# Four-strip partition layout for the state-space states: host parameter order, masks, phase, decay and angle tables, and the state matmuls and their scaling

A Trainium2 kernel in raw Bass, reviewed for correctness before it was run.

## The reference

~~~python
import numpy as np
import jax
import jax.numpy as jnp
def _softmax(x, axis=-1):
    return jax.nn.softmax(x, axis=axis)
def _gelu(x):
    return jax.nn.gelu(x, approximate=True)
def _silu(x):
    return jax.nn.silu(x)
def _sigmoid(x):
    return jax.nn.sigmoid(x)
def _layernorm(x, axis=-1, eps=1e-05):
    m = jnp.mean(x, axis=axis, keepdims=True)
    v = jnp.var(x, axis=axis, keepdims=True)
    return (x - m) / jnp.sqrt(v + eps)
def _scatter_add(tgt, idx, src, axis=0):
    return tgt.at[idx].add(src)
def _segment_sum(src, seg, n):
    return jax.ops.segment_sum(src, seg, n)
kernel_name = 'mk_seq_postln_d1_jaxref_r8_41af75'
def setup_inputs(seed: int=0):
    np.random.seed(seed)
    _w = jnp.asarray
    def _L0_attn_setup():
        import jax, jax.numpy as jnp
        import numpy as np
        from jax import lax
        H = 256
        N = 8
        B, L, D_MODEL = (4, 512, 128)
        D_CONV = 4
        def _s4d_kernel(log_dt, log_A_real, A_imag, C_re, C_im, L):
            dt = jnp.exp(log_dt)
            A = -jnp.exp(log_A_real) + 1j * A_imag
            C = C_re + 1j * C_im
            dtA = dt[:, None] * A
            Ct = C * (jnp.exp(dtA) - 1.0) / A
            t = jnp.arange(L, dtype=jnp.float32)
            vand = jnp.exp(dtA[:, :, None] * t)
            return 2.0 * jnp.einsum('hn,hnl->hl', Ct, vand).real
        key = jax.random.key(seed)
        ks = jax.random.split(key, 10)
        hidden_states = jax.random.normal(ks[0], (B, L, D_MODEL), dtype=jnp.float32)
        W_in = jax.random.normal(ks[1], (2 * H, D_MODEL), dtype=jnp.float32) / np.sqrt(D_MODEL)
        conv_w = jax.random.normal(ks[2], (H, D_CONV), dtype=jnp.float32) / np.sqrt(D_CONV)
        conv_b = jax.random.normal(ks[3], (H,), dtype=jnp.float32) * 0.1
        u = jax.random.uniform(ks[4], (H,), dtype=jnp.float32)
        log_dt = jnp.log(0.001) + u * (jnp.log(0.1) - jnp.log(0.001))
        log_A_real = jnp.log(0.5 * jnp.ones((H, N), dtype=jnp.float32))
        A_imag = jnp.pi * jnp.broadcast_to(jnp.arange(N, dtype=jnp.float32), (H, N)).copy()
        C_re = jax.random.normal(ks[5], (H, N), dtype=jnp.float32)
        C_im = jax.random.normal(ks[6], (H, N), dtype=jnp.float32)
        D = jnp.ones((H,), dtype=jnp.float32)
        W_out = jax.random.normal(ks[7], (D_MODEL, H), dtype=jnp.float32) / np.sqrt(H)
        return dict(hidden_states=hidden_states, W_in=W_in, conv_w=conv_w, conv_b=conv_b, log_dt=log_dt, log_A_real=log_A_real, A_imag=A_imag, C_re=C_re, C_im=C_im, D=D, W_out=W_out)
    _L0_attn_in = _L0_attn_setup()
    def _L0_ffn_setup():
        import jax, jax.numpy as jnp
        import numpy as np
        D_MODEL = 128
        D_FF = 512
        NUM_EXPERTS = 8
        key = jax.random.key(seed)
        ks = jax.random.split(key, 8)
        scale_in = 1.0 / np.sqrt(D_MODEL)
        scale_ff = 1.0 / np.sqrt(D_FF)
        x = jax.random.normal(ks[0], (4, 256, D_MODEL), dtype=jnp.float32)
        gate_w = jax.random.uniform(ks[1], (NUM_EXPERTS, D_MODEL), jnp.float32, -scale_in, scale_in)
        gate_b = jax.random.uniform(ks[2], (NUM_EXPERTS,), jnp.float32, -scale_in, scale_in)
        expert_bias = jnp.zeros((NUM_EXPERTS,), dtype=jnp.float32)
        w1 = jax.random.uniform(ks[3], (NUM_EXPERTS, D_MODEL, D_FF), jnp.float32, -scale_in, scale_in)
        b1 = jax.random.uniform(ks[4], (NUM_EXPERTS, D_FF), jnp.float32, -scale_in, scale_in)
        w2 = jax.random.uniform(ks[5], (NUM_EXPERTS, D_FF, D_MODEL), jnp.float32, -scale_ff, scale_ff)
        b2 = jax.random.uniform(ks[6], (NUM_EXPERTS, D_MODEL), jnp.float32, -scale_ff, scale_ff)
        return {'x': x, 'gate_w': gate_w, 'gate_b': gate_b, 'expert_bias': expert_bias, 'w1': w1, 'b1': b1, 'w2': w2, 'b2': b2}
    _L0_ffn_in = _L0_ffn_setup()
    _d = {'L0_attn_hidden_states': _L0_attn_in['hidden_states'], 'L0_attn_W_in': _L0_attn_in['W_in'], 'L0_attn_conv_w': _L0_attn_in['conv_w'], 'L0_attn_conv_b': _L0_attn_in['conv_b'], 'L0_attn_log_dt': _L0_attn_in['log_dt'], 'L0_attn_log_A_real': _L0_attn_in['log_A_real'], 'L0_attn_A_imag': _L0_attn_in['A_imag'], 'L0_attn_C_re': _L0_attn_in['C_re'], 'L0_attn_C_im': _L0_attn_in['C_im'], 'L0_attn_D': _L0_attn_in['D'], 'L0_attn_W_out': _L0_attn_in['W_out'], 'L0_ffn_gate_w': _L0_ffn_in['gate_w'], 'L0_ffn_gate_b': _L0_ffn_in['gate_b'], 'L0_ffn_expert_bias': _L0_ffn_in['expert_bias'], 'L0_ffn_w1': _L0_ffn_in['w1'], 'L0_ffn_b1': _L0_ffn_in['b1'], 'L0_ffn_w2': _L0_ffn_in['w2'], 'L0_ffn_b2': _L0_ffn_in['b2']}
    _x0 = _d['L0_attn_hidden_states']
    _d['L0_attn_hidden_states'] = jax.random.normal(jax.random.fold_in(jax.random.key(seed), 1), (8, 512, 128), dtype=_x0.dtype)
    del _x0
    return _d
def reference(L0_attn_hidden_states, L0_attn_W_in, L0_attn_conv_w, L0_attn_conv_b, L0_attn_log_dt, L0_attn_log_A_real, L0_attn_A_imag, L0_attn_C_re, L0_attn_C_im, L0_attn_D, L0_attn_W_out, L0_ffn_gate_w, L0_ffn_gate_b, L0_ffn_expert_bias, L0_ffn_w1, L0_ffn_b1, L0_ffn_w2, L0_ffn_b2):
    def _L0_attn_ref(hidden_states, W_in, conv_w, conv_b, log_dt, log_A_real, A_imag, C_re, C_im, D, W_out):
        import jax, jax.numpy as jnp
        import numpy as np
        from jax import lax
        H = 256
        N = 8
        B, L, D_MODEL = (4, 512, 128)
        D_CONV = 4
        def _s4d_kernel(log_dt, log_A_real, A_imag, C_re, C_im, L):
            dt = jnp.exp(log_dt)
            A = -jnp.exp(log_A_real) + 1j * A_imag
            C = C_re + 1j * C_im
            dtA = dt[:, None] * A
            Ct = C * (jnp.exp(dtA) - 1.0) / A
            t = jnp.arange(L, dtype=jnp.float32)
            vand = jnp.exp(dtA[:, :, None] * t)
            return 2.0 * jnp.einsum('hn,hnl->hl', Ct, vand).real
        B, L, _ = hidden_states.shape
        xz = jnp.einsum('bld,ed->bel', hidden_states, W_in)
        x, z = jnp.split(xz, 2, axis=1)
        w = conv_w.shape[-1]
        xp = jnp.pad(x, ((0, 0), (0, 0), (w - 1, 0)))
        x = lax.conv_general_dilated(xp, conv_w[:, None, :], (1,), 'VALID', dimension_numbers=('NCH', 'OIH', 'NCH'), feature_group_count=x.shape[1])
        x = jax.nn.silu(x + conv_b[None, :, None])
        k = _s4d_kernel(log_dt, log_A_real, A_imag, C_re, C_im, L)
        n = 2 * L
        y = jnp.fft.irfft(jnp.fft.rfft(x, n=n) * jnp.fft.rfft(k, n=n), n=n)[..., :L]
        y = y + x * D[None, :, None]
        y = y * jax.nn.silu(z)
        return jnp.einsum('bhl,dh->bld', y, W_out)
    def _L0_ffn_ref(x, gate_w, gate_b, expert_bias, w1, b1, w2, b2):
        import jax, jax.numpy as jnp
        import numpy as np
        D_MODEL = 128
        D_FF = 512
        NUM_EXPERTS = 8
        gate_logits = jnp.einsum('bsd,ed->bse', x, gate_w) + gate_b + expert_bias
        top_idx = jnp.argmax(gate_logits, axis=-1)
        out = jnp.zeros_like(x)
        for e in range(NUM_EXPERTS):
            mask = (top_idx == e)[..., None].astype(x.dtype)
            h = jax.nn.relu(jnp.einsum('bsd,df->bsf', x, w1[e]) + b1[e])
            y = jnp.einsum('bsf,fd->bsd', h, w2[e]) + b2[e]
            out = out + mask * y
        return out
    x = L0_attn_hidden_states
    x = _layernorm(x + _L0_attn_ref(x, L0_attn_W_in, L0_attn_conv_w, L0_attn_conv_b, L0_attn_log_dt, L0_attn_log_A_real, L0_attn_A_imag, L0_attn_C_re, L0_attn_C_im, L0_attn_D, L0_attn_W_out), axis=-1)
    x = _layernorm(x + _L0_ffn_ref(x, L0_ffn_gate_w, L0_ffn_gate_b, L0_ffn_expert_bias, L0_ffn_w1, L0_ffn_b1, L0_ffn_w2, L0_ffn_b2), axis=-1)
    return x
_drawn_inputs = setup_inputs
def setup_inputs(seed=0):
    import zlib
    import numpy as np
    out = dict(_drawn_inputs(seed))
    spreads = {'L0_attn_log_A_real': (-0.6931471824645996, 0.2),
     'L0_attn_D': (1.0, 0.2),
     'L0_ffn_expert_bias': (0.0, 0.1)}
    factors = {'L0_ffn_b1': 2.802}
    for name, (base, spread) in spreads.items():
        noise = np.random.default_rng([zlib.crc32(name.encode()), seed]).standard_normal(out[name].shape)
        drawn = base * np.exp(spread * noise) if base else spread * noise
        out[name] = jnp.asarray(drawn.astype(out[name].dtype))
    for name, factor in factors.items():
        out[name] = (out[name] * factor).astype(out[name].dtype)
    return out
~~~

## The kernel before

This version passed the check below.

Parts that the change does not touch are left out, as marked.

~~~python
import math
from contextlib import ExitStack
import numpy as np
import concourse.bass as bass
from concourse import mybir
F32 = mybir.dt.float32
I32 = mybir.dt.int32
U32 = mybir.dt.uint32
ALU = mybir.AluOpType
ACT = mybir.ActivationFunctionType
AX = mybir.AxisListType
P = 128
BATCH, SEQ, DM = 8, 512, 128
CHAN, STATES, TAPS = 256, 8, 4
EXPERTS, DFF = 8, 512
TOKENS = BATCH * SEQ
CHUNK = P
CHUNKS = SEQ // CHUNK
TILES = TOKENS // P
PAIRS = TILES // 2
GH = 8
GROUPS = CHAN // GH
LAGS = CHUNKS - 1
SCOLS = LAGS * BATCH
KLEN = CHUNK + 1
KROW = 2 * CHUNK
BLOCKS = TILES + EXPERTS - 1
REGION = TOKENS + P
EMPTY_ROW = EXPERTS // 2 * REGION
SLOT_ROWS = EMPTY_ROW + P
FILL_ROWS = 7
FILL_TURNS = SLOT_ROWS // P // FILL_ROWS
FILLS = (5, 5, 5, 4)
KINDS = EXPERTS + 1
MANY = 1000.0
QUADS = TILES // 4
ROW = DM + 4
TOKEN_COL = DM
NO_TOKEN = 1 << 17
FCH = DFF // P
EPS = 1e-5
MAGIC = float(1.5 * 2 ** 23)
TWO_PI = 6.2831850
QUARTER = float(math.pi / 2)
TURN = float(1.0 / (2.0 * math.pi))
T_SLOTS = 8
LAG_ORDER = (3, 1, 2)
X_BANKS, Z_BANKS = (0, 1, 4, 5), (2, 3, 6, 7)
A_BATCH = 4
XPAD = TAPS - 1
EARLY = 14
ROWS_RING, OUT_RING, STAGE_RING, DEEP = 12, 8, 4, 4
X1_RING = 8
def wait_past(engine, semaphore, count):
    if not isinstance(count, int) or count > 0:
        engine.wait_ge(semaphore, count)
def wait_apart(engine, semaphore, count):
    if not isinstance(count, int) or count > 0:
        engine.wait_ge(semaphore, count)
        engine.nop(nofuse=True)
def build(nc, hidden_t, w_in_t, conv_w, conv_b, states, d_skip, w_out, gate_w_t,
          gate_b, expert_bias, w1, b1, w2, b2, out):
    kext = nc.dram_tensor("kernel_rows", [CHAN, KROW], F32).ap()
    rows_dram = nc.dram_tensor("decay_and_turns", [2, GH * STATES * GROUPS], F32).ap()
    toeplitz = bass.AP(kext.tensor, 0, [[1, P], [KROW, CHAN], [1, CHUNK]])
    slots_dram = nc.dram_tensor("dispatched_rows", [SLOT_ROWS, ROW], F32).ap()
    out_rows = out.rearrange("b l d -> (b l) d")
    ctx = ExitStack()
    with ctx:
        def sb(name, shape, dt=F32):
            return ctx.enter_context(nc.sbuf_tensor(name, shape, dt))
        def sem(name):
            return ctx.enter_context(nc.semaphore(name))
        banks = ctx.enter_context(nc.psum_tensor("banks", [P, 8 * 512], F32))
        bank = [banks[:, i * 512:(i + 1) * 512] for i in range(8)]
        def backwards(i, at, count):
            return bass.AP(banks[:, :].tensor, i * 512 + at, [[8 * 512, P], [CHUNK, count], [-1, CHUNK]])
        X = sb("X", [P, CHAN, TILES])
        Z = sb("Z", [P, CHAN, TILES])
        BR = sb("BR", [P, 3 * 4096])
        CR = sb("CR", [P, GROUPS * KLEN])
        TR = sb("TR", [P, T_SLOTS * GH * CHUNK])
        RE = sb("RE", [P, 4096 + 3840])
        RW, EN = RE[:, 0:4096], RE[:, 4096:]
        Btab = BR[:, :].rearrange("p (m r n g) -> p m r n g", m=3, r=2, g=GROUPS)
        Ctab = CR[:, :].rearrange("p (g j) -> p g j", g=GROUPS)
        turnsC = BR[:, 0:GROUPS * KLEN].rearrange("p (g j) -> p g j", g=GROUPS)
        wholeC = BR[:, GROUPS * KLEN:GROUPS * KLEN + 16 * KLEN].rearrange("p (g j) -> p g j", g=16)
        Tring = TR[:, :].rearrange("p (s h u) -> p s h u", s=T_SLOTS, h=GH)
        Sel = TR[:, 0:1024].rearrange("p (g c) -> p g c", g=GROUPS)
        decay_row = RW[:, 0:2048]
        turns_row = RW[:, 2048:4096]
        decay = RE[:, 0:3 * 2048].rearrange("p (m c) -> p m c", m=LAGS)
        XT = sb("XT", [P, A_BATCH, XPAD + SEQ])
# ... lines 95 to 97 left out
        BC = Wx[:, :, :].rearrange("p t c -> p (t c)").rearrange("p (k m c) -> p k m c", k=2, m=4)
        V = Win[:, 0:2 * GH * SCOLS].rearrange("p (k h c) -> p k h c", k=2, h=GH)
# ... lines 100 to 115 left out
        LATE = 2048 + 384
# ... lines 117 to 123 left out
        XG = EN[:, 2816:3328].rearrange("p (k h t) -> p k h t", k=2, h=GH)
        YT = EN[:, 3328:3840].rearrange("p (k c) -> p k c", k=2)
        GT = RW[:, 0:2048].rearrange("p (s k c) -> p s k c", s=2, k=4)
# ... lines 127 to 132 left out
        LG = EN[:, 3712:3744].rearrange("p (k e) -> p k e", k=4)
        first = EN[:, 3744:3776].rearrange("p (k e) -> p k e", k=4)
        top = EN[:, 3776:3784].rearrange("p (i k) -> p i k", i=2)
        def late(at, shape, dt=F32):
            view = CR[:, LATE + 768 + at:LATE + 768 + at + shape]
            return view if dt == F32 else view.bitcast(dt)
# ... lines 139 to 153 left out
        OH = EN[:, 0:64].rearrange("p (s k e) -> p s k e", s=2, e=EXPERTS)
# ... lines 155 to 161 left out
        XS = rows_home[:, 0:ROWS_RING * ROW].rearrange("p (s c) -> p s c", s=ROWS_RING)
        F = rows_home[:, 2048:2048 + OUT_RING * DM].rearrange("p (s c) -> p s c", s=OUT_RING)
        stage_home = Z[:, :, :].rearrange("p t c -> p (t c)")
        WS = stage_home[:, 0:STAGE_RING * DFF].rearrange("p (s c) -> p s c", s=STAGE_RING)
        HT = stage_home[:, 2048:2048 + DEEP * DFF].rearrange("p (s c) -> p s c", s=DEEP)
# ... lines 167 to 269 left out
        LOG_DT, LOG_A, A_IM, C_RE, C_IM = range(5)
        (DT, EA, AR, AI, TURNS, TH, EM1, ER, CM1, WR, WI, T1, T2, PP, QQ, AXX, AYY, MX, RAT, PHI, AMP, DEN, T3,
         T4) = range(24)
        def block_of(step, behind):
            n = step - behind
            return n if 0 <= n < BLOCKS else None
        def table_values(engine, which, n, last):
            return nc.values_load_multi_w_load_instructions(
                which[0:1, n:n + 4], engines=[engine.engine], min_val=0, max_val=last,
                skip_runtime_bounds_check_because="the table is counted on the chip and clamped to its range")[1]
        def projected(slot, k):
            at = (k % 2) * (DM + EXPERTS)
            return bank[2 + slot * 2 + k // 2][:, at:at + DM + EXPERTS]
        def all_projected(slot, first_col, cols):
            pair = banks[:, (2 + slot * 2) * 512:(4 + slot * 2) * 512].rearrange("p (b c) -> p b c", b=2)
            return pair[:, :, 0:2 * (DM + EXPERTS)].rearrange("p b (k c) -> p b k c", k=2)[:, :, :, first_col:first_col + cols]
# ... lines 286 to 299 left out
        def _(sp):
            sp.dma_start(prm[:, :, :], states).then_inc(s_params, 16)
            sp.dma_start(cw_row[:, :], conv_w.rearrange("t c -> (t c)").unsqueeze(0)).then_inc(s_cw, 16)
            for b in range(2, A_BATCH):
                load_batch(sp, b)
            sp.dma_start(cbias[:, :], conv_b.to_broadcast([P, CHAN])).then_inc(s_cb, 16)
            sp.dma_start(dskip[:, :], d_skip).then_inc(s_late, 16)
            sp.dma_start(gwT[:, :], gate_w_t).then_inc(s_late, 16)
            sp.dma_start(gbias[:, 0, :], gate_b.to_broadcast([P, EXPERTS])).then_inc(s_late, 16)
            sp.dma_start(gbias[:, 1, :], expert_bias.to_broadcast([P, EXPERTS])).then_inc(s_late, 16)
            sp.wait_ge(s_dec, 2)
            sp.dma_start(rows_dram[0, :].rearrange("(n g) -> n g", g=GROUPS), sm[0:64, AR, :]).then_inc(s_rows, 16)
            sp.dma_start(rows_dram[1, :].rearrange("(n g) -> n g", g=GROUPS), sm[0:64, TURNS, :]).then_inc(s_rows, 16)
            sp.wait_ge(s_rows, 32)
            sp.dma_start(decay_row, rows_dram[0:1, :].to_broadcast([P, 2048])).then_inc(s_rowl, 16)
            sp.dma_start(turns_row, rows_dram[1:2, :].to_broadcast([P, 2048])).then_inc(s_rowl, 16)
            sp.wait_ge(s_empty, 1)
            rows_of = slots_dram.rearrange("(p n) c -> p (n c)", p=P).rearrange("p (t q) -> p t q", t=FILL_TURNS)
            filled = 0
            for b in range(A_BATCH, BATCH):
                turns = FILLS[b - A_BATCH]
                sp.wait_ge(s_a, (b - A_BATCH) * 2 + 2)
                load_batch(sp, b)
                sp.dma_start(rows_of[:, filled:filled + turns, :],
                             empties.unsqueeze(1).to_broadcast([P, turns, FILL_ROWS * ROW])).then_inc(s_fill, 16)
                filled += turns
            sp.wait_ge(s_kx, 3)
# ... lines 327 to 329 left out
            def load_toeplitz(r, k):
                group = r * T_SLOTS + k
                if not isinstance(r, int):
                    sp.wait_ge(s_tm, group - (T_SLOTS - 1))
                sp.dma_start(Tring[:, k, :, :], toeplitz[:, bass.ds(group * GH, GH), :]).then_inc(s_t[k], 16)
            for k in range(T_SLOTS):
                load_toeplitz(0, k)
            sp.wait_ge(s_xb, PAIRS)
            sp.dma_start(w_out_d, w_out).then_inc(s_wo, 16)
            with sp.Fori(1, GROUPS // T_SLOTS) as r:
                for k in range(T_SLOTS):
                    load_toeplitz(r, k)
            sp.wait_ge(s_y, GROUPS)
            sp.dma_start(B1, b1).then_inc(s_b1, 16)
            sp.dma_start(W2.rearrange("p e q -> p (e q)"), w2).then_inc(s_ew, 16)
            sp.dma_start(B2.rearrange("p e d -> p (e d)"), b2.to_broadcast([P, EXPERTS * DM])).then_inc(s_ew, 16)
            for n in range(QUADS - A_BATCH):
                sp.wait_ge(s_o, n * 4 + 4)
                load_batch(sp, n)
            last_row = EMPTY_ROW
            def load_slots(n, row):
                slot, turn = n % ROWS_RING, n // ROWS_RING
                if turn:
                    old = n - ROWS_RING
                    sp.wait_ge(s_out[old % OUT_RING], (old // OUT_RING + 1) * 16)
                sp.dma_start(XS[:, slot, :], slots_dram[bass.ds(row, P), :]).then_inc(s_xs[slot], 16)
            sp.wait_ge(s_be2, 1)
            sp.wait_ge(s_first, 1)
# ... lines 358 to 371 left out
        def _(pool):
            nc.gpsimd.memset(XT[:, :, 0:XPAD], 0.0).then_inc(s_pad, 1)
            nc.gpsimd.iota(jrow[:, :], [[1, KLEN]], base=0, channel_multiplier=0, allow_small_or_imprecise_dtypes=True)
            nc.gpsimd.iota(tau[:, :], [[CHUNK, LAGS]], base=CHUNK - 1, channel_multiplier=-1,
                           allow_small_or_imprecise_dtypes=True)\
              .then_inc(s_pad, 1)
            nc.gpsimd.memset(mask16[:, :], 1.0).then_inc(s_pstep, 1)
            nc.gpsimd.memset(empties, 0.0).then_inc(s_pstep, 1)
            pool.wait_ge(s_pstep, 2)
            nc.gpsimd.memset(empties.rearrange("p (n c) -> p n c", c=ROW)[:, :, TOKEN_COL].bitcast(U32), NO_TOKEN)\
              .then_inc(s_empty, 1)
            nc.gpsimd.affine_select(out=mask16[:, :], in_=mask16[:, :], compare_op=ALU.is_ge, fill=0.0, base=0,
                                    pattern=[[-GH, 2 * GH]], channel_multiplier=1).then_inc(s_pstep, 1)
            pool.wait_ge(s_pstep, 3)
            nc.gpsimd.affine_select(out=mask16[:, :], in_=mask16[:, :], compare_op=ALU.is_ge, fill=0.0, base=GH - 1,
                                    pattern=[[GH, 2 * GH]], channel_multiplier=-1).then_inc(s_pstep, 1)
            pool.wait_ge(s_pstep, 4)
            nc.gpsimd.tensor_tensor(mask8[:, :], mask16[:, 0:GH], mask16[:, GH:2 * GH], ALU.add).then_inc(s_const, 1)
            nc.gpsimd.memset(Sel, 0.0).then_inc(s_sel0, 1)
            nc.gpsimd.memset(Kx[:, :, :], 0.0).then_inc(s_const, 1)
            nc.gpsimd.memset(ident[:, :], 1.0)
            nc.gpsimd.memset(epscol[:, :], EPS)
            nc.gpsimd.memset(quarter[:, :], QUARTER).then_inc(s_pstep, 1)
            pool.wait_ge(s_pstep, 5)
            nc.gpsimd.affine_select(out=ident[:, :], in_=ident[:, :], compare_op=ALU.is_equal, fill=0.0, base=0,
                                    pattern=[[-1, P]], channel_multiplier=1).then_inc(s_const, 1)
            def group_tables(r, k):
                g = r * 2 + k
                wait_apart(pool, s_s, g - 1)
                one = bass.ds(g, 1)
                falls = decay.rearrange("p m (n g) -> p m n g", g=GROUPS)[:, :, :, one].rearrange("p m n g -> p m (n g)")
                nc.gpsimd.tensor_tensor(
                    BC[:, k, 0:LAGS, :].rearrange("p m (r n) -> p m r n", r=2),
                    Btab[:, :, :, :, one].rearrange("p m r n g -> p m r (n g)"),
                    falls.unsqueeze(2).to_broadcast([P, LAGS, 2, GH * STATES]), ALU.mult).then_inc(s_bc, 1)
            pool.wait_ge(s_c, 2)
            nc.gpsimd.memset(ones, 1.0)
            nc.gpsimd.iota(erow, [[-1, EXPERTS]], base=EXPERTS, channel_multiplier=0, allow_small_or_imprecise_dtypes=True)
            def up_or_down(view, first_up, step_up, first_down, step_down):
                pairs = view.rearrange("p (q r) -> p r q", r=2)
                for r, at, step in ((0, first_up, step_up), (1, first_down, step_down)):
                    nc.gpsimd.iota(pairs[:, r, :], [[step, EXPERTS // 2]], base=at, channel_multiplier=0,
                                   allow_small_or_imprecise_dtypes=True)
            up_or_down(ebase, 0, REGION, 1 - REGION, -REGION)
# ... lines 416 to 426 left out
            pool.wait_ge(s_a, PAIRS)
            nc.gpsimd.memset(before, 1.0).then_inc(s_cconst, 1)
            pool.wait_ge(s_cconst, 1)
            nc.gpsimd.affine_select(out=before, in_=before, compare_op=ALU.is_gt, fill=0.0, base=0, pattern=[[1, P]],
                                    channel_multiplier=-1).then_inc(s_cconst, 1)
            pool.wait_ge(s_bs, LAGS * 2)
            pool.wait_ge(s_be, LAGS)
            for k in range(2):
                group_tables(0, k)
# ... lines 436 to 438 left out
            def dispatch(s):
                at = quad_of(s, 0)
                if at:
# ... lines 442 to 447 left out
                    for k in range(4):
                        pool.indirect_dma_start(slots_dram, bass.IndirectOffsetOnAxis(pos[:, batch, k:k + 1], 0),
                                                X1[:, batch, k, :], None).then_inc(s_sc[batch], 16)
            pool.wait_ge(s_yc, GROUPS)
            nc.gpsimd.memset(cnt[:, 1, EXPERTS:], MANY)
            nc.gpsimd.memset(x1_tokens[:, :, TOKEN_COL + 1:], 0.0)
# ... lines 454 to 464 left out
        def _(act):
# ... lines 466 to 469 left out
            nc.scalar.activation(sm[:, DT, :], prm[:, LOG_DT, :], ACT.Exp)
            nc.scalar.activation(sm[:, EA, :], prm[:, LOG_A, :], ACT.Exp).then_inc(s_exp1, 1)
            act.wait_ge(s_dec, 1)
            nc.scalar.activation(sm[:, TH, :], sm[:, AR, :], ACT.Tanh, scale=0.5).then_inc(s_tanh, 1)
            act.wait_ge(s_ang, 1)
            nc.scalar.activation(smt[:, :, :], smt[:, :, :], ACT.Sin, scale=TWO_PI).then_inc(s_sin1, 1)
            def c_decay(groups):
                for g in groups:
                    last = nc.scalar.activation(Ctab[:, g, :], jrow[:, :], ACT.Exp, scale=sm[:, AR, g:g + 1])
                last.then_inc(s_ce, 1)
            act.wait_ge(s_pad, 2)
            c_decay(range(EARLY))
            act.wait_ge(s_rat, 1)
            nc.scalar.activation(sm[:, PHI, :], sm[:, RAT, :], ACT.Arctan).then_inc(s_atan, 1)
            nc.scalar.activation(sm[:, T4, :], sm[:, T3, :], ACT.Sqrt).then_inc(s_hyp, 1)
            def keep_z(i, k):
                n = i * 4 + k
                act.wait_ge(s_a, n + 1)
                nc.scalar.activation(z_pairs[:, :, k % 2, :, bass.ds(i * 2 + k // 2, 1)].rearrange("p c j b -> p j (c b)"),
                                     bank[Z_BANKS[k]][:, :].rearrange("p (j c) -> p j c", j=2), ACT.Copy).then_inc(s_z, 1)
            def state_sines(i):
                for q, scale, bias in ((1, TWO_PI, 0.0), (0, -TWO_PI, quarter[:, :])):
                    rows = Btab[:, LAG_ORDER[i] - 1, q, :, :].rearrange("p n g -> p (n g)")
                    act.wait_ge(s_bt, i * 2 + 2)
                    nc.scalar.activation(rows, rows, ACT.Sin, scale=scale, bias=bias).then_inc(s_bs, 1)
            def state_decay(lag):
                nc.scalar.activation(decay[:, lag, :], decay_row, ACT.Exp, scale=tau[:, lag:lag + 1]).then_inc(s_be, 1)
            def c_sines(half):
                part = turnsC[:, half * 16:half * 16 + 16, :].rearrange("p g j -> p (g j)")
                act.wait_ge(s_ct, half + 1)
                nc.scalar.activation(part, part, ACT.Sin, scale=TWO_PI).then_inc(s_cs, 1)
            def c_turns(half):
                act.wait_ge(s_phi, 1)
                for g in range(half * 16, half * 16 + 16):
                    last = nc.scalar.activation(turnsC[:, g, :], jrow[:, :], ACT.Identity, scale=sm[:, TURNS, g:g + 1],
                                                bias=sm[:, PHI, g:g + 1])
                last.then_inc(s_cl, 1)
            keep_z(0, 0)
            act.wait_ge(s_rowl, 32)
            state_decay(2)
            c_turns(0)
# ... lines 511 to 515 left out
            keep_z(1, 0)
            act.wait_ge(s_const, 3)
            c_sines(0)
            keep_z(1, 1)
# ... lines 520 to 530 left out
            keep_z(3, 1)
            act.wait_ge(s_bw, LAGS * 6)
            for lag in (1, 0):
                state_decay(lag)
            for k in range(2, 4):
                keep_z(3, k)
            def group_input(r, k):
                g = r * 2 + k
                wait_past(act, s_tm, g - 1)
                nc.scalar.activation(XG[:, k, :, :], X[:, bass.ds(g * GH, GH), :], ACT.Silu).then_inc(s_xg, 1)
            def group_product(r, k):
                g = r * 2 + k
# ... lines 543 to 601 left out
            def copy_slots(step):
                n = block_of(step, 0)
                if n is not None:
                    act.wait_ge(s_ep, n + 1)
                    wait_past(act, s_up, n - (DEEP - 1))
                    nc.scalar.activation(XsT[:, n % DEEP, :], bank[4 + n % 2][:, 0:P], ACT.Copy).then_inc(s_ext, 1)
            def expert_deviations(step):
                n = block_of(step, 5)
                if n is not None and (n % 2 or n == BLOCKS - 1):
                    part = slice(n // 2 * 2 % DEEP, n % DEEP + 1)
                    act.wait_ge(s_f4, n + 1)
                    nc.scalar.activation(esd[:, part], emv[:, part, 1], ACT.Sqrt, bias=epscol[:, :]).then_inc(s_f5, 1)
            def bias_and_relu(step, experts):
                n = block_of(step, 1)
                if n is not None:
# ... lines 617 to 619 left out
                    for c in range(FCH):
                        last = nc.scalar.activation(HT[:, slot, c * P:c * P + P], bank[n % 4][:, c * P:c * P + P], ACT.Relu,
                                                    bias=B1[:, bass.ds(experts[n % 4] * FCH + c, 1)])
                    last.then_inc(s_ht, 1)
            act.wait_ge(s_be2, 1)
            experts = table_values(act, bexp, 0, EXPERTS - 1)
# ... lines 626 to 635 left out
        def _(dve):
            steps = [0]
            def done(instruction):
                steps[0] += 1
                instruction.then_inc(s_vstep, 1)
                dve.wait_ge(s_vstep, steps[0])
            tt = nc.vector.tensor_tensor
            ts = nc.vector.tensor_scalar
            stt = nc.vector.scalar_tensor_tensor
            v = lambda i: sm[:, i, :]
            nc.vector.memset(one_row[:, :], 1.0).then_inc(s_one, 1)
            done(nc.vector.memset(phase[0:64, :], 0.25))
            done(nc.vector.memset(phase[64:128, :], 0.5))
            dve.wait_ge(s_exp1, 1)
            dve.wait_ge(s_params, 16)
            done(stt(v(AR), v(DT), -1.0, v(EA), ALU.mult, ALU.mult))
            done(stt(v(AI), v(DT), TURN, prm[:, A_IM, :], ALU.mult, ALU.mult))
            nc.vector.tensor_copy(v(TURNS), v(AI)).then_inc(s_dec, 2)
            done(ts(smt[:, 1, :], v(AI), 0.5, None, ALU.mult))
            done(nc.vector.tensor_copy(smt[:, 0, :], v(AI)))
            done(ts(sm[:, T1:T1 + 2, :], smt[:, :, :], MAGIC, MAGIC, ALU.add, ALU.subtract))
            tt(smt[:, :, :], smt[:, :, :], sm[:, T1:T1 + 2, :], ALU.subtract).then_inc(s_ang, 1)
            dve.wait_ge(s_win, 16)
            dve.wait_ge(s_cwb, 2)
            for j in range(2):
                tt(Wx[:, j * 2:j * 2 + 2, :], Win[:, 0:CHAN].unsqueeze(1).to_broadcast([P, 2, CHAN]),
                   bank[6 + j][:, :].rearrange("p (t c) -> p t c", t=2), ALU.mult).then_inc(s_wx, 1)
            def bias(i, k):
                n = i * 4 + k
                dve.wait_ge(s_a, n + 1)
                b = bass.ds(i * 2 + k // 2, 1)
                tt(x_pairs[:, :, k % 2, :, b].rearrange("p c j b -> p j (c b)"),
                   bank[X_BANKS[k]][:, :].rearrange("p (j c) -> p j c", j=2),
                   cbias[:, :].unsqueeze(1).to_broadcast([P, 2, CHAN]), ALU.add).then_inc(s_xb, 1)
            def state_turns(i, step):
                lag = tau[:, LAG_ORDER[i] - 1:LAG_ORDER[i]]
                for half in range(2):
                    row = turns_row[:, half * 1024:half * 1024 + 1024]
                    part = Btab[:, LAG_ORDER[i] - 1, :, half * 32:half * 32 + 32, :].rearrange("p r n g -> p r (n g)")
                    cosine, sine = part[:, 0, :], part[:, 1, :]
                    if step:
                        dve.wait_ge(s_bw, i * 6 + ((step - 1) * 2 + half + 1))
                    if step == 0:
                        ts(cosine, row, lag, MAGIC, ALU.mult, ALU.add).then_inc(s_bw, 1)
                    elif step == 1:
                        ts(cosine, cosine, MAGIC, None, ALU.subtract).then_inc(s_bw, 1)
                    elif step == 2:
                        stt(sine, row, lag, cosine, ALU.mult, ALU.subtract).then_inc(s_bw, 1)
                    else:
                        stt(cosine, sine, -1.0, sine, ALU.mult, ALU.max).then_inc(s_bt, 1)
            dve.wait_ge(s_cb, 16)
            dve.wait_ge(s_ang, 1)
            dve.wait_ge(s_tanh, 1)
            done(ts(v(T1), v(TH), -1.0, 1.0, ALU.mult, ALU.add))
            done(nc.vector.reciprocal(v(T2), v(T1)))
            done(stt(v(EM1), v(TH), 2.0, v(T2), ALU.mult, ALU.mult))
            done(ts(v(ER), v(EM1), 1.0, None, ALU.add))
            dve.wait_ge(s_sin1, 1)
            done(stt(v(CM1), smt[:, 1, :], -2.0, smt[:, 1, :], ALU.mult, ALU.mult))
            done(stt(v(T1), v(CM1), 1.0, v(EM1), ALU.add, ALU.mult))
            done(tt(v(WR), v(T1), v(CM1), ALU.add))
# ... lines 697 to 716 left out
            done(tt(v(T1), v(RAT), v(RAT), ALU.mult))
            ts(v(T3), v(T1), 1.0, None, ALU.add).then_inc(s_rat, 1)
            dve.wait_ge(s_rat, 1)
            done(tt(v(T1), v(EA), v(EA), ALU.mult))
# ... lines 721 to 736 left out
            reflect(T1, 0.0)
            dve.wait_ge(s_const, 1)
            ts(v(PHI), v(PHI), phase[:, :], None, ALU.add).then_inc(s_phi, 1)
            dve.wait_ge(s_hyp, 1)
            done(tt(v(AMP), v(T4), v(DEN), ALU.mult))
# ... lines 742 to 745 left out
            def c_fraction(half):
# ... lines 747 to 749 left out
                done(ts(whole, part, MAGIC, MAGIC, ALU.add, ALU.subtract))
                tt(part, part, whole, ALU.subtract).then_inc(s_ct, 1)
            def c_table(half):
                part = slice(half * 16, half * 16 + 16)
                dve.wait_ge(s_ce, 2)
                dve.wait_ge(s_cs, half + 1)
                tt(Ctab[:, part, :], Ctab[:, part, :], turnsC[:, part, :], ALU.mult).then_inc(s_c, 1)
            dve.wait_ge(s_rowl, 32)
            state_turns(0, 0)
            state_turns(0, 1)
# ... lines 760 to 785 left out
            bias(3, 0)
            dve.wait_ge(s_const, 2)
            dve.wait_ge(s_late, 64)
            dve.wait_ge(s_kp, 1)
            for j in range(2):
                nc.vector.tensor_copy(Kx[:, j:j + 1, 0:CHUNK], backwards(4 + j, CHUNK - 1, 1))\
                  .then_inc(s_kx, 1)
            dve.wait_ge(s_kx, 2)
            tt(Kx[:, :, CHUNK - 1], Kx[:, :, CHUNK - 1], dskip[:, :], ALU.add).then_inc(s_kx, 1)
            for k in range(1, 4):
                bias(3, k)
            def states(r, k):
                g = r * 2 + k
                dve.wait_ge(s_s, g + 1)
                wait_past(dve, s_y, g - 1)
                stt(V[:, k, :, :], bank[6 + k][:, 0:GH * SCOLS].rearrange("p (h c) -> p h c", h=GH),
                    sm[:, AMP, bass.ds(g, 1)], mask8[:, :].unsqueeze(2).to_broadcast([P, GH, SCOLS]), ALU.mult, ALU.mult)\
                    .then_inc(s_v, 1)
            def output(r, k):
                g = r * 2 + k
                group = X[:, bass.ds(g * GH, GH), :].rearrange("p h t -> p (h t)")
                gates = Z[:, bass.ds(g * GH, GH), :].rearrange("p h t -> p (h t)")
                dve.wait_ge(s_zs, r + 1)
                dve.wait_ge(s_y, g + 1)
                tt(group, bank[4 + k][:, 0:GH * TILES], gates, ALU.mult).then_inc(s_yc, 1)
            dve.wait_ge(s_a, PAIRS)
            dve.wait_ge(s_const, 3)
            dve.wait_ge(s_late, 64)
            ts(centre[:, 0:DM], ident[:, :], 1.0 / DM, None, ALU.subtract).then_inc(s_ctr, 1)
            tt(gbias[:, 2, :], gbias[:, 0, :], gbias[:, 1, :], ALU.add).then_inc(s_ctr, 1)
            states(0, 0)
# ... lines 817 to 823 left out
            dve.wait_ge(s_gwp, 1)
            nc.vector.tensor_copy(centre[:, DM:], bank[2][:, 0:EXPERTS]).then_inc(s_gw, 1)
            output(GROUPS // 2 - 1, 1)
            dve.wait_ge(s_wop, 1)
            nc.vector.tensor_copy(Wo.rearrange("p j c -> p (j c)"), bank[3][:, 0:2 * (DM + EXPERTS)])\
              .then_inc(s_wox, 1)
            def scale(s):
                at = quad_of(s, 1)
                if at:
                    n, slot, batch = at
                    dve.wait_ge(s_sd, n + 1)
                    nc.vector.reciprocal(rs[:, slot, :], sd[:, slot, :]).then_inc(s_rs, 1)
            def each_expert(a):
                return a.unsqueeze(2).to_broadcast([P, 4, EXPERTS])
            def choose(s):
                at = quad_of(s, 1)
                if at:
# ... lines 841 to 846 left out
                    dve.wait_ge(s_lg, n * 2 + 1)
                    tt(LG, LG, gbias[:, 2, :].unsqueeze(1).to_broadcast([P, 4, EXPERTS]), ALU.add).then_inc(s_lg, 1)
                    dve.wait_ge(s_lg, n * 2 + 2)
                    nc.vector.tensor_reduce(top[:, 0, :], LG, AX.X, ALU.max).then_inc(s_top, 1)
                    dve.wait_ge(s_top, n * 4 + 1)
                    tt(first, LG, each_expert(top[:, 0, :]), ALU.is_equal).then_inc(s_top, 1)
                    dve.wait_ge(s_top, n * 4 + 2)
                    tt(first, first, erow.unsqueeze(1).to_broadcast([P, 4, EXPERTS]), ALU.mult).then_inc(s_top, 1)
                    dve.wait_ge(s_top, n * 4 + 3)
                    nc.vector.tensor_reduce(top[:, 1, :], first, AX.X, ALU.max).then_inc(s_top, 1)
# ... lines 857 to 958 left out
        def _(pe):
            mm = nc.tensor.matmul
            def project(i, k):
# ... lines 962 to 969 left out
                for j in range(2):
# ... lines 971 to 976 left out
                    last = mm(bank[Z_BANKS[k]][:, j * CHAN:(j + 1) * CHAN], XT[:, slot, at:at + CHUNK], Win[:, CHAN:],
                              start=True, stop=True)
                last.then_inc(s_a, 1)
            pe.wait_ge(s_one, 1)
            pe.wait_ge(s_cw, 16)
            for j in range(2):
                mm(bank[6 + j][:, :], one_row[:, :], cw_row[:, j * 512:j * 512 + 512], start=True, stop=True).then_inc(s_cwb, 1)
            pe.wait_ge(s_wx, 2)
            pe.wait_ge(s_pad, 1)
# ... lines 986 to 991 left out
            for q in range(4):
                for strip in range(4):
                    for half in range(2):
                        g = half * 16 + strip * 4 + q
                        last = mm(bank[4 + half][strip * 32:strip * 32 + 32, 0:CHUNK], Sel[:, g, :], Ctab[:, g, 0:CHUNK],
                                  start=(q == 0), stop=(q == 3))
            last.then_inc(s_kp, 1)
            for i, k in steps[13:]:
                project(i, k)
            def mix(r, k):
                g = r * T_SLOTS + k
                s, yt = bank[6 + k % 2], bank[k % 2]
                xg = XG[:, k % 2, :, :]
                out_s = s[:, 0:GH * SCOLS].rearrange("p (h c) -> p h c", h=GH)
                pe.wait_ge(s_xg, g + 1)
                pe.wait_ge(s_bc, g + 1)
                wait_past(pe, s_v, g - 1)
                for lag in range(LAGS):
                    cols = SCOLS - lag * BATCH
                    last = mm(out_s[:, :, lag * BATCH:], BC[:, k % 2, lag, :], xg[:, :, 0:cols], start=(lag == 0),
                              stop=(lag == LAGS - 1))
                last.then_inc(s_s, 1)
                pe.wait_ge(s_t[k], (r + 1) * 16)
                wait_past(pe, s_yt, g - 1)
                for h in range(GH):
                    at, part = h // 4 * P, h % 4 * TILES
                    last = mm(yt[part:part + TILES, at:at + P], xg[:, h, :], Tring[:, k, h, :], start=True, stop=True)
                last.then_inc(s_tm, 1)
            def finish(r, k):
                g, slot = r * T_SLOTS + k, k % 2
# ... lines 1022 to 1032 left out
            pe.wait_ge(s_kx, 2)
            pe.wait_ge(s_const, 3)
            mix(0, 0)
            for k in range(1, T_SLOTS):
# ... lines 1037 to 1043 left out
            pe.wait_ge(s_late, 64)
            mm(bank[2][:, 0:EXPERTS], centre[:, 0:DM], gwT[:, :], start=True, stop=True).then_inc(s_gwp, 1)
            finish(GROUPS // T_SLOTS - 1, T_SLOTS - 1)
            pe.wait_ge(s_gw, 1)
            pe.wait_ge(s_wo, 16)
            for j in range(2):
                last = mm(bank[3][:, j * (DM + EXPERTS):(j + 1) * (DM + EXPERTS)], w_out_d[:, j * P:j * P + P], centre[:, :],
                          start=True, stop=True)
            last.then_inc(s_wop, 1)
            pe.wait_ge(s_yc, GROUPS)
            def transpose_gated(s):
                at = quad_of(s, 0)
                if at:
                    n, slot, batch = at
                    for k in range(4):
                        wait_past(pe, s_gt, n * 2 + (k // 2 - 1))
                        for j in range(2):
                            at = (k % 2) * 256 + j * P
                            last = nc.tensor.transpose(bank[k // 2][:, at:at + P], X[:, j * P:j * P + P, batch + k * BATCH],
                                                       ident[:, :])
                        last.then_inc(s_tp, 1)
            def output_projection(s):
                at = quad_of(s, 1)
# ... lines 1067 to 1103 left out
            def transpose_slots(step):
                n = block_of(step, 0)
                if n is not None:
                    pe.wait_ge(s_xs[n % ROWS_RING], (n // ROWS_RING + 1) * 16)
                    wait_past(pe, s_ext, n - 1)
                    nc.tensor.transpose(bank[4 + n % 2][:, 0:P], XS[:, n % ROWS_RING, 0:DM], ident[:, :]).then_inc(s_ep, 1)
            def up(step):
                n = block_of(step, 1)
                if n is not None:
# ... lines 1113 to 1116 left out
                    for c in range(FCH):
                        last = mm(bank[n % 4][:, c * P:c * P + P], WS[:, stage, c * P:c * P + P], XsT[:, n % DEEP, :],
                                  start=True, stop=True)
                    last.then_inc(s_up, 1)
            def down(step, experts):
                n = block_of(step, 3)
                if n is not None:
# ... lines 1124 to 1126 left out
                    for c in range(FCH):
                        last = mm(bank[6 + n % 2][:, 0:P], HT[:, n % DEEP, c * P:c * P + P],
                                  W2[:, e, c * DM:(c + 1) * DM].rearrange("p e d -> p (e d)"),
                                  start=(c == 0), stop=(c == FCH - 1))
                    last.then_inc(s_dn, 1)
            experts = ()
            for step in range(BLOCKS + 3):
# ... lines 1134 to 1138 left out
_ORDER = ("hidden_t", "w_in_t", "conv_w", "conv_b", "states", "d_skip",
          "w_out", "gate_w_t", "gate_b", "expert_bias", "w1", "b1", "w2", "b2")
def kernel(**inputs):
    import numpy as _np
    import concourse.bacc as _bacc
    from concourse import mybir as _mybir
    from concourse.bass_utils import run_bass_kernel_spmd as _run
    a = {name: _np.asarray(value) for name, value in inputs.items()}
    def by_group(x):
        return x.reshape((GH, GROUPS) + x.shape[1:]).swapaxes(0, 1).reshape(x.shape)
    def by_state(x):
        x = x.reshape(GH, GROUPS, STATES).transpose(0, 2, 1).reshape(GH * STATES, GROUPS)
        return _np.concatenate([x, x])
    hidden = a["L0_attn_hidden_states"]
    w_in = a["L0_attn_W_in"]
    laid = {
        "hidden_t": hidden.transpose(2, 0, 1),
        "w_in_t": _np.concatenate([by_group(w_in[:CHAN]), by_group(w_in[CHAN:])]).T,
        "conv_w": by_group(a["L0_attn_conv_w"]).T,
        "conv_b": by_group(a["L0_attn_conv_b"])[None],
        "states": _np.stack([by_state(x) for x in (
            _np.broadcast_to(a["L0_attn_log_dt"][:, None], (CHAN, STATES)), a["L0_attn_log_A_real"],
# ... lines 1161 to 1173 left out
    for name in _ORDER:
        x = _np.ascontiguousarray(laid[name])
        arrays[name] = x
        args.append(nc.dram_tensor(name, x.shape, _mybir.dt.from_np(x.dtype), kind="ExternalInput").ap())
    args.append(nc.dram_tensor("out", (BATCH, SEQ, DM), F32, kind="ExternalOutput").ap())
# ... lines 1179 to 1182 left out
~~~

## The change

The 128 state rows of a channel group are reordered from (cosine or sine, channel, state) to (strip, cosine or sine, channel of the pair, state), so that each 32-partition strip holds two complete channels. The state matmul for each lag then becomes four 32-column matmuls, each streaming only its own two channels, instead of one matmul that streams all eight and has most of its product masked away. The PSUM state tile shrinks from 192 to 48 columns. The Vector engine broadcasts it over the strips and masks it back into the block layout that the output matmuls already consume.

~~~diff
--- before.py
+++ after.py
@@ -18,8 +18,10 @@
 CHUNKS = SEQ // CHUNK
 TILES = TOKENS // P
 PAIRS = TILES // 2
 GH = 8
+STRIPS, STRIP = 4, 32
+PAIR = GH // STRIPS
 GROUPS = CHAN // GH
 LAGS = CHUNKS - 1
 SCOLS = LAGS * BATCH
 KLEN = CHUNK + 1
@@ -60,9 +62,9 @@
         engine.nop(nofuse=True)
 def build(nc, hidden_t, w_in_t, conv_w, conv_b, states, d_skip, w_out, gate_w_t,
           gate_b, expert_bias, w1, b1, w2, b2, out):
     kext = nc.dram_tensor("kernel_rows", [CHAN, KROW], F32).ap()
-    rows_dram = nc.dram_tensor("decay_and_turns", [2, GH * STATES * GROUPS], F32).ap()
+    rows_dram = nc.dram_tensor("decay_and_turns", [2, P * GROUPS], F32).ap()
     toeplitz = bass.AP(kext.tensor, 0, [[1, P], [KROW, CHAN], [1, CHUNK]])
     slots_dram = nc.dram_tensor("dispatched_rows", [SLOT_ROWS, ROW], F32).ap()
     out_rows = out.rearrange("b l d -> (b l) d")
     ctx = ExitStack()
@@ -81,9 +83,9 @@
         CR = sb("CR", [P, GROUPS * KLEN])
         TR = sb("TR", [P, T_SLOTS * GH * CHUNK])
         RE = sb("RE", [P, 4096 + 3840])
         RW, EN = RE[:, 0:4096], RE[:, 4096:]
-        Btab = BR[:, :].rearrange("p (m r n g) -> p m r n g", m=3, r=2, g=GROUPS)
+        Btab = BR[:, :].rearrange("p (m s r n g) -> p m s r n g", m=3, s=STRIPS, r=2, g=GROUPS)
         Ctab = CR[:, :].rearrange("p (g j) -> p g j", g=GROUPS)
         turnsC = BR[:, 0:GROUPS * KLEN].rearrange("p (g j) -> p g j", g=GROUPS)
         wholeC = BR[:, GROUPS * KLEN:GROUPS * KLEN + 16 * KLEN].rearrange("p (g j) -> p g j", g=16)
         Tring = TR[:, :].rearrange("p (s h u) -> p s h u", s=T_SLOTS, h=GH)
@@ -307,13 +309,16 @@
             sp.dma_start(gwT[:, :], gate_w_t).then_inc(s_late, 16)
             sp.dma_start(gbias[:, 0, :], gate_b.to_broadcast([P, EXPERTS])).then_inc(s_late, 16)
             sp.dma_start(gbias[:, 1, :], expert_bias.to_broadcast([P, EXPERTS])).then_inc(s_late, 16)
             sp.wait_ge(s_dec, 2)
-            sp.dma_start(rows_dram[0, :].rearrange("(n g) -> n g", g=GROUPS), sm[0:64, AR, :]).then_inc(s_rows, 16)
-            sp.dma_start(rows_dram[1, :].rearrange("(n g) -> n g", g=GROUPS), sm[0:64, TURNS, :]).then_inc(s_rows, 16)
+            sp.dma_start(rows_dram[0, :].rearrange("(n g) -> n g", g=GROUPS), sm[:, AR, :]).then_inc(s_rows, 16)
+            sp.dma_start(rows_dram[1, :].rearrange("(n g) -> n g", g=GROUPS), sm[:, TURNS, :]).then_inc(s_rows, 16)
             sp.wait_ge(s_rows, 32)
-            sp.dma_start(decay_row, rows_dram[0:1, :].to_broadcast([P, 2048])).then_inc(s_rowl, 16)
-            sp.dma_start(turns_row, rows_dram[1:2, :].to_broadcast([P, 2048])).then_inc(s_rowl, 16)
+            run = P * GROUPS // STRIPS // 2
+            for k, row in ((0, decay_row), (1, turns_row)):
+                cosine_rows = rows_dram[k, :].rearrange("(s r q) -> r s q", s=STRIPS, r=2)[0:1, :, :]
+                sp.dma_start(row.rearrange("p (s q) -> p s q", s=STRIPS), cosine_rows.to_broadcast([P, STRIPS, run]))\
+                  .then_inc(s_rowl, 16)
             sp.wait_ge(s_empty, 1)
             rows_of = slots_dram.rearrange("(p n) c -> p (n c)", p=P).rearrange("p (t q) -> p t q", t=FILL_TURNS)
             filled = 0
             for b in range(A_BATCH, BATCH):
@@ -380,12 +385,12 @@
             pool.wait_ge(s_pstep, 2)
             nc.gpsimd.memset(empties.rearrange("p (n c) -> p n c", c=ROW)[:, :, TOKEN_COL].bitcast(U32), NO_TOKEN)\
               .then_inc(s_empty, 1)
             nc.gpsimd.affine_select(out=mask16[:, :], in_=mask16[:, :], compare_op=ALU.is_ge, fill=0.0, base=0,
-                                    pattern=[[-GH, 2 * GH]], channel_multiplier=1).then_inc(s_pstep, 1)
+                                    pattern=[[-STRIP // 2, 2], [-STRIP, STRIPS], [-STATES, PAIR]], channel_multiplier=1).then_inc(s_pstep, 1)
             pool.wait_ge(s_pstep, 3)
-            nc.gpsimd.affine_select(out=mask16[:, :], in_=mask16[:, :], compare_op=ALU.is_ge, fill=0.0, base=GH - 1,
-                                    pattern=[[GH, 2 * GH]], channel_multiplier=-1).then_inc(s_pstep, 1)
+            nc.gpsimd.affine_select(out=mask16[:, :], in_=mask16[:, :], compare_op=ALU.is_ge, fill=0.0, base=STATES - 1,
+                                    pattern=[[STRIP // 2, 2], [STRIP, STRIPS], [STATES, PAIR]], channel_multiplier=-1).then_inc(s_pstep, 1)
             pool.wait_ge(s_pstep, 4)
             nc.gpsimd.tensor_tensor(mask8[:, :], mask16[:, 0:GH], mask16[:, GH:2 * GH], ALU.add).then_inc(s_const, 1)
             nc.gpsimd.memset(Sel, 0.0).then_inc(s_sel0, 1)
             nc.gpsimd.memset(Kx[:, :, :], 0.0).then_inc(s_const, 1)
@@ -398,13 +403,13 @@
             def group_tables(r, k):
                 g = r * 2 + k
                 wait_apart(pool, s_s, g - 1)
                 one = bass.ds(g, 1)
-                falls = decay.rearrange("p m (n g) -> p m n g", g=GROUPS)[:, :, :, one].rearrange("p m n g -> p m (n g)")
+                falls = decay.rearrange("p m (s n g) -> p (m s) n g", s=STRIPS, g=GROUPS)[:, :, :, one].rearrange("p m n g -> p m (n g)")
                 nc.gpsimd.tensor_tensor(
-                    BC[:, k, 0:LAGS, :].rearrange("p m (r n) -> p m r n", r=2),
-                    Btab[:, :, :, :, one].rearrange("p m r n g -> p m r (n g)"),
-                    falls.unsqueeze(2).to_broadcast([P, LAGS, 2, GH * STATES]), ALU.mult).then_inc(s_bc, 1)
+                    BC[:, k, 0:LAGS, :].rearrange("p m (s r n) -> p (m s) r n", s=STRIPS, r=2),
+                    Btab[:, :, :, :, :, one].rearrange("p m s r n g -> p (m s) r (n g)"),
+                    falls.unsqueeze(2).to_broadcast([P, LAGS * STRIPS, 2, PAIR * STATES]), ALU.mult).then_inc(s_bc, 1)
             pool.wait_ge(s_c, 2)
             nc.gpsimd.memset(ones, 1.0)
             nc.gpsimd.iota(erow, [[-1, EXPERTS]], base=EXPERTS, channel_multiplier=0, allow_small_or_imprecise_dtypes=True)
             def up_or_down(view, first_up, step_up, first_down, step_down):
@@ -488,9 +493,9 @@
                 nc.scalar.activation(z_pairs[:, :, k % 2, :, bass.ds(i * 2 + k // 2, 1)].rearrange("p c j b -> p j (c b)"),
                                      bank[Z_BANKS[k]][:, :].rearrange("p (j c) -> p j c", j=2), ACT.Copy).then_inc(s_z, 1)
             def state_sines(i):
                 for q, scale, bias in ((1, TWO_PI, 0.0), (0, -TWO_PI, quarter[:, :])):
-                    rows = Btab[:, LAG_ORDER[i] - 1, q, :, :].rearrange("p n g -> p (n g)")
+                    rows = Btab[:, LAG_ORDER[i] - 1, :, q, :, :].rearrange("p s n g -> p s (n g)")
                     act.wait_ge(s_bt, i * 2 + 2)
                     nc.scalar.activation(rows, rows, ACT.Sin, scale=scale, bias=bias).then_inc(s_bs, 1)
             def state_decay(lag):
                 nc.scalar.activation(decay[:, lag, :], decay_row, ACT.Exp, scale=tau[:, lag:lag + 1]).then_inc(s_be, 1)
@@ -643,10 +648,8 @@
             ts = nc.vector.tensor_scalar
             stt = nc.vector.scalar_tensor_tensor
             v = lambda i: sm[:, i, :]
             nc.vector.memset(one_row[:, :], 1.0).then_inc(s_one, 1)
-            done(nc.vector.memset(phase[0:64, :], 0.25))
-            done(nc.vector.memset(phase[64:128, :], 0.5))
             dve.wait_ge(s_exp1, 1)
             dve.wait_ge(s_params, 16)
             done(stt(v(AR), v(DT), -1.0, v(EA), ALU.mult, ALU.mult))
             done(stt(v(AI), v(DT), TURN, prm[:, A_IM, :], ALU.mult, ALU.mult))
@@ -669,11 +672,11 @@
                    cbias[:, :].unsqueeze(1).to_broadcast([P, 2, CHAN]), ALU.add).then_inc(s_xb, 1)
             def state_turns(i, step):
                 lag = tau[:, LAG_ORDER[i] - 1:LAG_ORDER[i]]
                 for half in range(2):
-                    row = turns_row[:, half * 1024:half * 1024 + 1024]
-                    part = Btab[:, LAG_ORDER[i] - 1, :, half * 32:half * 32 + 32, :].rearrange("p r n g -> p r (n g)")
-                    cosine, sine = part[:, 0, :], part[:, 1, :]
+                    row = turns_row[:, half * 1024:half * 1024 + 1024].rearrange("p (s q) -> p s q", s=2)
+                    part = Btab[:, LAG_ORDER[i] - 1, half * 2:half * 2 + 2, :, :, :].rearrange("p s r n g -> p s r (n g)")
+                    cosine, sine = part[:, :, 0, :], part[:, :, 1, :]
                     if step:
                         dve.wait_ge(s_bw, i * 6 + ((step - 1) * 2 + half + 1))
                     if step == 0:
                         ts(cosine, row, lag, MAGIC, ALU.mult, ALU.add).then_inc(s_bw, 1)
@@ -683,8 +686,11 @@
                         stt(sine, row, lag, cosine, ALU.mult, ALU.subtract).then_inc(s_bw, 1)
                     else:
                         stt(cosine, sine, -1.0, sine, ALU.mult, ALU.max).then_inc(s_bt, 1)
             dve.wait_ge(s_cb, 16)
+            dve.wait_ge(s_const, 1)
+            done(nc.vector.tensor_reduce(phase[:, :], mask16[:, GH:2 * GH], AX.X, ALU.add))
+            done(ts(phase[:, :], phase[:, :], 0.25, 0.25, ALU.mult, ALU.add))
             dve.wait_ge(s_ang, 1)
             dve.wait_ge(s_tanh, 1)
             done(ts(v(T1), v(TH), -1.0, 1.0, ALU.mult, ALU.add))
             done(nc.vector.reciprocal(v(T2), v(T1)))
@@ -797,10 +803,13 @@
             def states(r, k):
                 g = r * 2 + k
                 dve.wait_ge(s_s, g + 1)
                 wait_past(dve, s_y, g - 1)
-                stt(V[:, k, :, :], bank[6 + k][:, 0:GH * SCOLS].rearrange("p (h c) -> p h c", h=GH),
-                    sm[:, AMP, bass.ds(g, 1)], mask8[:, :].unsqueeze(2).to_broadcast([P, GH, SCOLS]), ALU.mult, ALU.mult)\
+                shape = [P, STRIPS, PAIR, SCOLS]
+                stt(V[:, k, :, :].rearrange("p (s h) c -> p s h c", s=STRIPS),
+                    bank[6 + k][:, 0:PAIR * SCOLS].rearrange("p (h c) -> p h c", h=PAIR).unsqueeze(1).to_broadcast(shape),
+                    sm[:, AMP, bass.ds(g, 1)],
+                    mask8[:, :].rearrange("p (s h) -> p s h", s=STRIPS).unsqueeze(3).to_broadcast(shape), ALU.mult, ALU.mult)\
                     .then_inc(s_v, 1)
             def output(r, k):
                 g = r * 2 + k
                 group = X[:, bass.ds(g * GH, GH), :].rearrange("p h t -> p (h t)")
@@ -1001,16 +1010,18 @@
             def mix(r, k):
                 g = r * T_SLOTS + k
                 s, yt = bank[6 + k % 2], bank[k % 2]
                 xg = XG[:, k % 2, :, :]
-                out_s = s[:, 0:GH * SCOLS].rearrange("p (h c) -> p h c", h=GH)
+                out_s = s[:, 0:PAIR * SCOLS].rearrange("p (h c) -> p h c", h=PAIR)
                 pe.wait_ge(s_xg, g + 1)
                 pe.wait_ge(s_bc, g + 1)
                 wait_past(pe, s_v, g - 1)
                 for lag in range(LAGS):
                     cols = SCOLS - lag * BATCH
-                    last = mm(out_s[:, :, lag * BATCH:], BC[:, k % 2, lag, :], xg[:, :, 0:cols], start=(lag == 0),
-                              stop=(lag == LAGS - 1))
+                    for strip in range(STRIPS):
+                        at = slice(strip * STRIP, (strip + 1) * STRIP)
+                        last = mm(out_s[at, :, lag * BATCH:], BC[:, k % 2, lag, at],
+                                  xg[:, strip * PAIR:(strip + 1) * PAIR, 0:cols], start=(lag == 0), stop=(lag == LAGS - 1))
                 last.then_inc(s_s, 1)
                 pe.wait_ge(s_t[k], (r + 1) * 16)
                 wait_past(pe, s_yt, g - 1)
                 for h in range(GH):
@@ -1146,10 +1157,10 @@
     a = {name: _np.asarray(value) for name, value in inputs.items()}
     def by_group(x):
         return x.reshape((GH, GROUPS) + x.shape[1:]).swapaxes(0, 1).reshape(x.shape)
     def by_state(x):
-        x = x.reshape(GH, GROUPS, STATES).transpose(0, 2, 1).reshape(GH * STATES, GROUPS)
-        return _np.concatenate([x, x])
+        x = x.reshape(STRIPS, PAIR, GROUPS, STATES).transpose(0, 1, 3, 2).reshape(STRIPS, 1, PAIR * STATES, GROUPS)
+        return _np.concatenate([x, x], axis=1).reshape(P, GROUPS)
     hidden = a["L0_attn_hidden_states"]
     w_in = a["L0_attn_W_in"]
     laid = {
         "hidden_t": hidden.transpose(2, 0, 1),
~~~

## The check

The check is the build for the chip, then a run in the instruction-level simulator with its race detector on. The run must end, and the outputs must be finite and agree with the reference within bounds. The ways it can end:

A. it passes
B. a data race: two accesses to the same memory (SBUF, PSUM or DRAM) that nothing orders, a PSUM bank conflict among them
C. a semaphore race: a wait that different increments can meet, or an increment or clear that is not ordered with a wait and can change what the wait sees
D. deadlock or hang: instructions wait on each other for ever, whether the build finds the cycle, the simulator stops, or the run times out
E. NaN or inf turns up in an output or on the way
F. wrong values: finite, but they differ from the reference by more than the check allows
G. a read of memory that was never written or still holds another tile's data, or an access out of bounds
H. the build refuses the kernel: no space, an operand or instruction that the hardware rules do not allow, or a check of the builder such as low-precision accumulation
I. the chip stops the program with an error

## The review, before the run

**Layout, end to end.** `by_state` now gives row 32·s + 16·r + 8·pair + n, with channel h = 2·s + pair.
- `mask16` keeps p − 16r − 32s − 8·pair in [0, 7]. `-STRIP // 2` is −16, and the counts 2·4·2 fill the 16 columns.
- Adding the two halves gives `mask8` in (s, pair) order, which is h. Whatever is built from `mask8` therefore still indexes channels correctly.
- `phase` is 0.25 + 0.25·(sum of the r = 1 half), so 0.25 or 0.5, exactly.
- `BC` is viewed as `(s r n)`, so its columns match these rows.

**DRAM round trip.** Each row of `rows_dram` is now 4096 words, in (s, r, q) order with `run` = 512. `[0:1, :, :]` takes r = 0 at stride 1024, giving 4·512 = 2048 words in (s, pair·n, g) order. `decay` and `state_turns` read that order. Two loads of 16 still meet `wait_ge(s_rowl, 32)`.

**Tables.** `Btab` keeps a lag stride of 4·2·16·32 = 4096. Half 0 is strips 0 and 1, half 1 is strips 2 and 3, and the `s_bw` and `s_bt` counts are unchanged. `state_sines` waits for both halves before it touches all four strips. In `group_tables`, (m s) merges for all three operands: 128 = 4·32, 4096 = 4·1024, 2048 = 4·512. That leaves [P, 12, 2, 16], three free dimensions as before.

**Aliasing.** `turnsC` is `BR` 0 to 4127 and `wholeC` is 4128 to 6191. Lag 3 starts at 8192 and is clear of both. For lag 1, step 0 used to write only 0 to 2047, inside the first half of `turnsC` (0 to 2063). It now also writes 2048–2559 and 3072–3583, nearly all in the second half. This is harmless only if `c_table(1)` precedes `state_turns(1, 0)`. The calls are in lines left out, so this cannot be closed by a quoted line, though finishing both C tables first is the natural order.

**PSUM.** Four strips write the same 48 columns of one bank in four different quadrants. By the Trainium skill's "PSUM — Partial Sum Buffer", a start clears the flags per bank and quadrant, so `start=(lag == 0)` for each strip cannot disturb the others. The `Sel` matmuls already use this form with strips up to partition 96. Lag 0 writes all 2·24 columns, so `states` reads nothing unwritten. `last` is the last matmul issued, and PE completes in order. `wait_past(pe, s_v, g - 1)` still protects the bank on reuse.

**Mask and phase synchronisation.** The reduction of `mask16` follows `wait_ge(s_const, 1)`, which the `mask8` add raises after `s_pstep` 4. The Pool path to that add has no wait on DVE, so there is no cycle. `done` waits for each of the two phase steps. Two `done` calls were removed and two added.

**Scaling into V.** The bank is broadcast over s, and `mask8` zeroes every foreign strip. `V` is fully written and finite, with the shape that the output matmuls had before.

**Least trusted: builder limits.** The new `stt` operands have three free dimensions [4, 2, 24], against two before. The output collapses to 192 contiguous elements, the bank to [0,4],[1,48] and the mask to [1,8],[0,24], so each fits two dimensions if the build merges them. A build with a tighter limit that does not merge would refuse it. A second doubt is the three-level `affine_select` pattern over a flat [P, 16] operand, whose element counts do agree.

**Numerics.** Each product has the same 128-term fp32 contraction as before. Only the discarded products are gone.

Chances: A 0.70, B 0.05, C 0.01, D 0.02, E 0.01, F 0.07, G 0.02, H 0.11, I 0.01.

Forecast: A.

## The result

The version passed the check. It also gave the right result on a Trainium2 chip.

## Which parts matter

Each of these was run through the same check:

- the change without its part at lines 85 to 315 (from `Btab = BR[:, :].rearrange("p (m r n g) -> p m r n g", m=3, r=2, g=GROU`) of the kernel before: was refused by the build ("AssertionError: in_.size() = 2048, out.size() = 4096 in_.shape = (64, 32), out.shape = (128, 32) /   line 1187, in kernel: build(nc, *args) /   line 301, in build: @block.sync")
- the change without its part at lines 384 to 492 (from `pattern=[[-GH, 2 * GH]], channel_multiplier=1).then_inc(s_pstep, 1)`) of the kernel before: was refused by the build ("ValueError: Input dims and shape must have the same length. input_dims = [["p"], ["m"], ["r"], ["n"], ["g"]], input_shape = [128, 3, 4, 2, 1, 32] /   line 1190, in kernel: build(nc, *args) /   line 376, in build: @block.gpsimd")
- the change without its part at lines 1005 to 1151 (from `out_s = s[:, 0:GH * SCOLS].rearrange("p (h c) -> p h c", h=GH)`) of the kernel before: gave wrong values ("output 0 (8, 512, 128): relative error 5.344e-01 (under 2e-2 is asked for); farthest at (0, 506, 9): -2.644235372543335 for 2.897995948791504")

## Why

The layout change holds because every visible use of the 128 state rows moved to the same order, row 32·s + 16·r + 8·pair + n.

**Host order and masks.** `by_state` stacks the two copies with `axis=1`, inside each strip. The pattern `[[-STRIP // 2, 2], [-STRIP, STRIPS], [-STATES, PAIR]]` and its mirror, with `base=STATES - 1`, leave a one where p − 16r − 32s − 8·pair lies in 0 to 7. The sum of the two halves runs over (s, pair), which is h. Keeping the old `phase` memsets over 0:64 and 64:128 would have given 64 of the 128 rows the other half's phase: 32 sine rows below 64 and 32 cosine rows above (not run).

**Reading the mask.** `dve.wait_ge(s_const, 1)` now stands before the `tensor_reduce` of `mask16`. Pool issues every printed increment of `s_const` after `pool.wait_ge(s_pstep, 4)`, so both selections are complete whichever increment satisfies the wait. Without that wait, nothing visible would order the read (not run).

**Row tables.** `sm[:, AR, :]` stores 4096 words, and `[0:1, :, :]` takes the cosine run of 512 words from each strip. Broadcasting the first 2048 words instead would deliver both runs of strips 0 and 1 and nothing of strips 2 and 3 (not run).

**The shared PSUM bank.** Four strips write the same 48 columns in four quadrants. The Trainium skill's "PSUM — Partial Sum Buffer" has a starting matmul clear written-bits per bank and quadrant, and lets different column tiles write one bank on disjoint partitions. `start=(lag == 0)` is therefore needed on each strip and harms none. On a chip, starting only on strip 0 would let the others, from group 2 on, add to the sums that group g − 2 left in the same bank with their bits set (not run). `wait_past(pe, s_v, g - 1)` still guards each bank from group 2 on, since group g − 2 used it last.

**Scaling.** `states` reads 0 to 47, all written at lag 0 because 2·24 = 48, and `mask8` zeroes the copies that belong to other strips.

**The partial runs.** Leaving out lines 384 to 492 stopped the build on a five-name rearrange of a six-dimensional `Btab`. Leaving out lines 85 to 315 stopped it on 2048 against 4096 elements. Both show only that the shapes must move together; they do not test the values of the masks or of the row loads. Leaving out lines 1005 to 1151 gave relative error 5.344e-01. That run keeps the old `mix` and the old `by_state`. With the old `mix`, columns 0 to 47 hold channels 0 and 1 for every row, so strips 1 to 3 read the wrong channels. With the old host order, the parameters sit on the wrong rows. The run does not separate the two.

**Not settled by lines shown.** For lag 1, `state_turns` step 0 now reaches columns 2048–2559 and 3072–3583, which overlap the second half of `turnsC`. The order of those calls is left out. Before the change, step 2 already wrote 2048 to 4095 there, so the same dependence existed two steps later. The filling of `Sel` after its zeroing and most of the body of `finish` are also left out. The pass covers them, with the race detector on, but no printed line explains them.

## On a chip

The version also gave the right result on a Trainium2 chip, so the per-quadrant written-bits, which the PSUM skill page reports as measured on trn2, and the four-column-tile use of one bank, which it quotes from AWS, are not left to the simulator alone. What stays open is timing in other runs, for instance an order between engines that this one run happened to meet; of what is shown, only the simulator's race detector bears on that, and nothing tests whether the change is faster.

## The review in hindsight

The forecast was right. The deciding step was treating the row order as one contract and following it from `by_state` through masks, `phase`, the DRAM rows, `Btab`, `BC`, the PSUM strips and `V`, together with the count "four different quadrants" for the shared columns.

The largest doubt, that the build might refuse the operands with free dimensions [4, 2, 24], is closed: the build took them. So is the doubt over the three-level `affine_select` pattern on a flat operand.

The `turnsC` overlap was worked out correctly and rightly left open, because the call order is in omitted lines. It could have been weighed more exactly: in the old layout the sine half of lag 1 was 2048 to 4095, written at step 2, so the second C table already had to be finished by then. The change only brought that need forward to step 0.

## What to carry to other kernels

When the order of the partition rows changes, list every producer and consumer of those rows and check that each follows the same formula: host arrays, masks, per-row constants, tables and matmul slices. Shape checks catch only some half-done moves; here two omitted parts were refused by the build, while a third built and gave a relative error of 5.344e-01. When one matmul is split into column strips that share bank columns, give each 32-partition quadrant its own start, because trn2 clears the written-bits per bank and quadrant, and check that no other accumulation group is open in that bank and quadrant, since the start would clear its bits too.
